# A change to a kernel

A Trainium2 kernel in raw Bass. Each change is traced through the code before it is run; then its result is given, and at the end why.

## The inputs

From the reference program:

~~~python
kernel_name = 'mk_seq_postln_d4_jaxref_r8_66d21c'
~~~

The reference program's inputs, by name, type and shape:

~~~text
L0_attn_tokens: float32 [8, 256, 128]
L0_attn_norm_w: float32 [128]
L0_attn_a: float32 [16, 64, 64]
L0_attn_b: float32 [16, 8, 64]
L0_attn_c: float32 [16, 64, 8]
L0_attn_skip: float32 [16, 8]
L0_attn_w_out: float32 [128, 128]
L0_attn_b_out: float32 [128]
L0_ffn_router_w: float32 [8, 128]
L0_ffn_w1: float32 [8, 128, 256]
L0_ffn_w2: float32 [8, 256, 128]
L1_attn_latent_queries: float32 [1, 64, 16, 8]
L1_attn_W_k: float32 [128, 128]
L1_attn_W_v: float32 [128, 128]
L1_attn_W_g: float32 [1024, 128]
L1_attn_W_p: float32 [128, 128]
L1_ffn_gate_w: float32 [64, 128]
L1_ffn_gate_bias: float32 [64]
L1_ffn_eg_w: float32 [64, 64, 128]
L1_ffn_eu_w: float32 [64, 64, 128]
L1_ffn_ed_w: float32 [64, 128, 64]
L1_ffn_sg_w: float32 [128, 128]
L1_ffn_su_w: float32 [128, 128]
L1_ffn_sd_w: float32 [128, 128]
L2_attn_Wq: float32 [128, 128]
L2_attn_Wk: float32 [128, 128]
L2_attn_Wv: float32 [128, 256]
L2_attn_Wg: float32 [128, 256]
L2_attn_Wgk: float32 [128, 4]
L2_attn_bgk: float32 [4]
L2_attn_Wo: float32 [256, 128]
L2_attn_gnorm_w: float32 [64]
L2_ffn_router_w: float32 [160, 128]
L2_ffn_expert_bias: float32 [160]
L2_ffn_w_gate: float32 [160, 64, 128]
L2_ffn_w_down: float32 [160, 128, 64]
L2_ffn_w_gate_shared: float32 [64, 128]
L2_ffn_w_down_shared: float32 [128, 64]
L3_attn_ln1_w: float32 [6, 128]
L3_attn_ln1_b: float32 [6, 128]
L3_attn_wq: float32 [6, 128, 128]
L3_attn_wk: float32 [6, 128, 128]
L3_attn_wv: float32 [6, 128, 128]
L3_attn_wo: float32 [6, 128, 128]
L3_attn_bo: float32 [6, 128]
L3_attn_ln2_w: float32 [6, 128]
L3_attn_ln2_b: float32 [6, 128]
L3_attn_w1: float32 [6, 128, 512]
L3_attn_w2: float32 [6, 512, 128]
L3_ffn_router_prob: float32 [4, 256, 4]
L3_ffn_norm_w: float32 [128]
L3_ffn_norm_b: float32 [128]
L3_ffn_q_w: float32 [128, 128]
L3_ffn_q_b: float32 [128]
L3_ffn_k_w: float32 [128, 128]
L3_ffn_k_b: float32 [128]
L3_ffn_v_w: float32 [128, 128]
L3_ffn_v_b: float32 [128]
L3_ffn_o_w: float32 [128, 128]
L3_ffn_o_b: float32 [128]
~~~

## The kernel

This version passes the check below. Parts that the changes do not touch are left out, as marked.

~~~python
from contextlib import ExitStack
import numpy as np
import concourse.bass as bass
from concourse import mybir
STAGES = '01234567'
F32 = mybir.dt.float32
BF16 = mybir.dt.bfloat16
F16 = mybir.dt.float16
ALU = mybir.AluOpType
ACT = mybir.ActivationFunctionType
AX = mybir.AxisListType
B, T, C = 8, 256, 128
N = B * T
P = 128
NT = N // P
NQ = 4
QW = N // NQ
LN_EPS = 1e-5
class Sems:
    def __init__(self, nc):
        self.nc, self.n, self.held = nc, 0, []
    def new(self, *names):
        out = []
        for name in names:
            guard = self.nc.semaphore(f"{name}_{self.n}")
            out.append(guard.__enter__())
            self.held.append((guard, out[-1]))
            self.n += 1
        return out if len(out) > 1 else out[0]
    def clear(self, first=0):
        nums = sorted(s.num for _, s in self.held[first:])
        run = 0
        for n in range(1, len(nums) + 1):
            if n == len(nums) or nums[n] != nums[n - 1] + 1:
                self.nc.gpsimd.sem_clear(range(nums[run], nums[n - 1] + 1))
                run = n
        self.nc.all_engine_barrier()
    def give_back(self):
        self.clear()
        for guard, _ in self.held:
            guard.__exit__(None, None, None)
# ... lines 42 to 48 stand in the diff
    G = NT // 4
    HT = NT // 2
    ps, ident = S.psum, S.ident
    with (nc.sbuf_tensor(f"ln_stat{S.sems.n}", [P, NT, 6], F32) as stats,
          nc.sbuf_tensor(f"ln_mv{S.sems.n}", [P, NT, 2], F32) as mv,
          nc.sbuf_tensor(f"ln_sd{S.sems.n}", [P, NT], F32) as std,
          nc.sbuf_tensor(f"ln_rs{S.sems.n}", [P, NT], F32) as rstd,
# ... lines 56 to 61 left out
        def _(pe):
            for g in range(G):
                for j in range(4):
                    i = 4 * g + j
                    last = nc.tensor.transpose(ps[:, g, j * C:(j + 1) * C], src[:, i * P:(i + 1) * P], ident[:])
                last.then_inc(rows_in, 1)
            if out is None:
                for g in range(G):
                    wait_normed(pe, g)
                    for j in range(4):
                        last = nc.tensor.transpose(ps[:, G + g, j * P:(j + 1) * P], rows[:, 4 * g + j, :], ident[:])
                    last.then_inc(back, 1)
# ... lines 74 to 117 left out
        def _(act):
            for h in range(2):
                half = slice(h * HT, (h + 1) * HT)
                act.wait_ge(aggr_s, h + 1)
                nc.scalar.activation(std[:, half], mv[:, half, 1], ACT.Sqrt, bias=S.eps_ap(eps)).then_inc(std_s, 1)
                g = 2 * h + 1
                act.wait_ge(shift_s, h + 1)
                for i in range(4 * g, 4 * g + 4):
# ... lines 126 to 133 stand in the diff
                    q = dst[:, g * QW:(g + 1) * QW]
                    if gain is None:
# ... lines 136 to 139 left out
        def _(engine):
            if pool is not None:
                pool(engine)
        @block.sync
        def _(sp):
            if sync is not None:
                sync(sp)
            if out is not None:
                rows_out = out.rearrange("b t c -> (b t) c").rearrange("(i p) c -> p i c", p=P)
                for g in range(G):
                    wait_normed(sp, g)
                    sp.dma_start(rows_out[:, 4 * g:4 * g + 4, :], rows[:, 4 * g:4 * g + 4, :]).then_inc(stored, 16)
                sp.wait_ge(stored, 16 * G)
def l0_attn(nc, S, A):
    NP, GP, K = 8, 4, 16
# ... lines 155 to 158 left out
    with ExitStack() as ctx:
        def sb(name, shape, dt=F32):
            return ctx.enter_context(nc.sbuf_tensor(name, shape, dt))
        rows = sb("rn_rows", [P, NT, C])
# ... lines 163 to 167 left out
        cols = sb("rn_cols", [P, 3])
# ... lines 169 to 184 left out
        block = ctx.enter_context(nc.Block(no_gpsimd_drain=True))
        at_hi, at_lo, c_hi, c_lo = [w_parts[:, n] for n in range(4)]
# ... lines 187 to 192 stand in the diff
            "rms_raw_up", "rms_base", "rms_sq", "rms_std", "rms_rstd", "rms_scaled", "rms_rows_up")
        xhi_s, xn_s, xlo_s, at_s, athi_s, atlo_s, bhi_s, b_s_done, chi_s, c_done = S.sems.new(
# ... lines 195 to 217 left out
        def _(sp):
# ... lines 219 to 231 left out
            for g in range(4):
# ... lines 233 to 237 left out
                            .then_inc(xs_got[g], 16)
# ... lines 239 to 244 stand in the diff
            pool.wait_ge(b_got, 16)
            nc.gpsimd.tensor_copy(b_s[:], b_w[:]).then_inc(bhi_s, 1)
            pool.wait_ge(bhi_s, 1)
            nc.gpsimd.tensor_tensor(b_s[32:64], b_w[32:64], b_s[32:64], ALU.subtract).then_inc(b_s_done, 1)
            pool.wait_ge(b_s_done, 1)
            pool.wait_ge(c_got, 16)
            nc.gpsimd.tensor_copy(c_hi, c_w[:]).then_inc(chi_s, 1)
            pool.wait_ge(chi_s, 1)
            nc.gpsimd.tensor_tensor(c_lo, c_w[:], c_hi, ALU.subtract).then_inc(c_done, 1)
# ... lines 254 to 416 left out
class Router:
    def __init__(self, nc, S, ctx, tag, E, EX, rows, w_router, top_k, score, weigh, bias=None, groups=None):
        def sb(name, shape, dt=F32):
            return ctx.enter_context(nc.sbuf_tensor(f"{tag}_{name}", shape, dt))
        self.nc, self.S, self.E, self.EX, self.rows, self.w_router, self.top_k = nc, S, E, EX, rows, w_router, top_k
# ... lines 422 to 436 stand in the diff
    def turned(self, n):
        h, c, q = self.turns[n]
# ... lines 439 to 451 stand in the diff
            if i % 2:
                last.then_inc(self.logits, 1)
        pe.wait_ge(self.score_s, NT // 2)
# ... lines 455 to 467 left out
        nc, ps, E = self.nc, self.S.psum, self.E
        halves = self.halves
# ... lines 470 to 496 left out
    def vector(self, dve):
        nc, ps, E, top_k = self.nc, self.S.psum, self.E, self.top_k
        sc, raw, comb = self.sc, self.raw, self.comb
        count = [0]
        def step(ins):
            count[0] += 1
            ins.then_inc(self.step_s, 1)
            dve.wait_ge(self.step_s, count[0])
        def choose(h, values, width, k, taken, into):
# ... lines 506 to 513 left out
            for i in tiles:
                last = nc.vector.match_replace(into[:, i, :], want[:, i, :], values[:, i, :], taken)
# ... lines 516 to 524 stand in the diff
                    last = nc.vector.tensor_tensor(raw[:, 2 * b:2 * b + 2, :],
                                                   ps[:, b, 0:2 * E].rearrange("p (i e) -> p i e", e=E),
                                                   self.bias_sb[:].unsqueeze(1).broadcast_to([P, 2, E]), ALU.add)\
                        .then_inc(self.score_s, 1)
                dve.wait_ge(self.score_s, 4 * h + 4)
# ... lines 530 to 536 stand in the diff
                step(nc.vector.tensor_tensor(self.gmask[:, half, :], self.replaced[:, half, 0:8], self.gsc[:, half, 0:8],
# ... lines 538 to 570 left out
        weights(1)
        for n in range(0, len(self.turns), 2):
# ... lines 573 to 579 stand in the diff
    NB = 3 if gated else 4
    ON_POOL = () if gated else ()
    ON_DVE = tuple(n for n in range(NQ) if n not in ON_POOL)
    ps = S.psum
    acc = [ps[:, n, :] for n in range(NQ)]
    gate_done, up_done, act_done, hu_done, hw_done, hi_done, lo_dve, lo_pool, down_done, split_hi, split_done, \
        split_start = S.sems.new(*(f"{tag}_{n}" for n in ("gate", "up", "act", "hu", "hw", "hi", "lo_dve", "lo_pool", "down",
# ... lines 587 to 592 stand in the diff
    comb = sb("comb", [P, UB, N], F32)
    stage = sb("stage", [P, UB, COLS], F32)
    w_hi, w_lo = sb("whi", [P, UB, COLS], F16), sb("wlo", [P, UB, COLS], F16)
# ... lines 596 to 616 left out
    def wait_low(engine, at, k):
        s, n = k // NQ, k % NQ
        lo, own = (lo_pool, ON_POOL) if n in ON_POOL else (lo_dve, ON_DVE)
        engine.wait_ge(lo, at(s, len(own), own.index(n) + 1))
# ... lines 621 to 633 stand in the diff
            with sp.Fori(0, U // UB - 1) as j:
                for s in range(UB):
                    sp.wait_ge(split_done, j * UB + (s + 1))
# ... lines 637 to 641 left out
        def _(pool):
# ... lines 643 to 648 left out
            def body(at, turn, first):
                for s in range(UB):
# ... lines 651 to 656 left out
                    nc.gpsimd.tensor_tensor(w_lo[:, s, :], stage[:, s, :], w_hi[:, s, :], ALU.subtract)\
                        .then_inc(split_done, 1)
                    for n in ON_POOL:
                        if not first or s > 0:
                            low(at, NQ * (s - 1) + n)
# ... lines 662 to 667 stand in the diff
            def product(out, cols, s, n):
                cut = slice(n * QW, (n + 1) * QW)
# ... lines 670 to 725 left out
        def _(dve):
# ... lines 727 to 731 left out
            def body(at, turn, first):
                for k in range(NQ * UB):
# ... lines 734 to 745 left out
                    if (n - 1) % NQ in ON_DVE and (not first or k >= 1):
                        low(at, k - 1)
# ... lines 748 to 766 stand in the diff
# ... lines 767 to 779 left out
def split_on(dve, sem, count, hi, lo, full):
    nc = dve.bass
    nc.vector.tensor_copy(hi, full).then_inc(sem, 1)
    dve.wait_ge(sem, count)
    return nc.vector.tensor_tensor(lo, full, hi, ALU.subtract)
def products(nc, out, lhs, rhs, first=True, last=True, skip=False):
# ... lines 786 to 789 left out
def l1_attn(nc, S, A):
    H, L, D, CH = 16, 64, 8, 128
    NCH = T // CH
    NP = H // 2
    VW = 2 * D + 2
# ... lines 795 to 807 stand in the diff
          nc.sbuf_tensor("la_athi", [P, B, NP, VW], F16) as at_hi,
          nc.sbuf_tensor("la_atlo", [P, B, NP, VW], F16) as at_lo,
          nc.sbuf_tensor("la_wT", [P, N], F32) as wT):
        def cols(a, n=P):
            return w_hi[:, a:a + n], w_lo[:, a:a + n]
# ... lines 813 to 833 stand in the diff
                        last = products(nc, ps[:, 2 * half + n, :], wk, (seen[0][:, cut], seen[1][:, cut]))
                    last.then_inc(k_up, 1)
                for b in range(B):
                    if b >= 4:
                        pe.wait_ge(done_s, b - 3)
                    for n in range(NCH):
                        last = products(nc, ps[n * L:(n + 1) * L, 4 + b % 4, 0:P], (seen[0][:, b, n], seen[1][:, b, n]),
                                        W_V)
                    last.then_inc(v_up, 1)
            @block.scalar
            def _(act):
                for b in range(B):
                    act.wait_ge(v_up, b + 1)
                    for n in range(NCH):
                        r = slice(n * L, (n + 1) * L)
                        last = nc.scalar.activation(v_hi[r, b, :, n, 0:2 * D],
                                                    ps[r, 4 + b % 4, 0:P].rearrange("p (c d) -> p c d", c=NP), ACT.Copy)
                    last.then_inc(v_high, 1)
            @block.vector
            def _(dve):
                for n in range(NCH):
                    r, other = slice(n * L, (n + 1) * L), slice((1 - n) * L, (2 - n) * L)
                    nc.vector.memset(v_hi[other, :, :, n, :], 0.0)
# ... lines 857 to 864 stand in the diff
                    for m, t in enumerate((kc, kr)):
# ... lines 866 to 885 left out
        s_up, mx_s, sub_s, exp_s, t_up, t_hi, t_lo, o_up, at_s, small = S.sems.new(
            *(f"lb_{n}" for n in ("s_up", "max", "sub", "exp", "t_up", "t_hi", "t_lo", "o_up", "at", "small")))
# ... lines 888 to 930 left out
            def _(act):
                def step(j, k):
                    if live(j, k - 1, B):
                        wait(act, t_up, j, k)
                        wait(act, o_up, j, k - 2)
                        nc.scalar.activation(pt_hi[:, (k - 1) % 2, :], turned, ACT.Copy).then_inc(t_hi, 1)
                    if live(j, k, B):
                        wait(act, sub_s, j, k + 1)
                        wait(act, t_up, j, k - 1)
                        nc.scalar.activation(e[:, k % 2, :], z[:, k % 2, :], ACT.Exp, scale=SC).then_inc(exp_s, 1)
                pipeline(act, B, 1, step)
# ... lines 942 to 981 left out
        g_up, mx_s, sub_s, exp_s, t_up, t_hi, t_lo, o_up, rec_s, row_s, w_up, w_out = S.sems.new(
            *(f"lc_{n}" for n in ("g_up", "max", "sub", "exp", "t_up", "t_hi", "t_lo", "o_up", "rec", "row", "w_up",
                                  "w_out")))
# ... lines 985 to 1024 left out
            def _(act):
                def step(j, k):
                    if live(j, k - 1, NT):
                        wait(act, t_up, j, k)
                        wait(act, o_up, j, k - 2)
                        nc.scalar.activation(et_hi[:, (k - 1) % 2, :], turned, ACT.Copy).then_inc(t_hi, 1)
                    if live(j, k, NT):
                        wait(act, sub_s, j, k + 1)
                        wait(act, t_up, j, k - 1)
                        nc.scalar.activation(e[:, k % 2, :], z[:, k % 2, :], ACT.Exp, scale=SC).then_inc(exp_s, 1)
                    if live(j, k - 3, NT):
                        wait(act, w_up, j, k - 2)
                        nc.scalar.activation(wT[:, bass.ds(j * (2 * P) + (k - 3) * P, P)], ps[:, 7, 0:P], ACT.Copy)\
                            .then_inc(w_out, 1)
                pipeline(act, NT, 3, step)
# ... lines 1040 to 1073 left out
            def _(dve):
                split_on(dve, wp_s, 1, wt_hi[:], wt_lo[:], wT[:]).then_inc(wp_s, 1)
                for n in range(NQ):
                    cut = slice(n * QW, (n + 1) * QW)
                    dve.wait_ge(y_up, n + 1)
                    nc.vector.tensor_tensor(S.rT[:, cut], S.xT[:, cut], ps[:, n, :], ALU.add)
            @block.tensor
            def _(pe):
                pe.wait_ge(wp_s, 2)
                for n in range(NQ):
                    cut = slice(n * QW, (n + 1) * QW)
                    products(nc, ps[:, n, :], W_P, (wt_hi[:, cut], wt_lo[:, cut])).then_inc(y_up, 1)
def l2_attn(nc, S, A):
    H, DK, DV = 4, 32, 64
    HV = H * DV
    TB = T // P
    PAIRS = 3 * P
    ps = S.psum
    WN = 2 * P + 2 * HV + H
    with ExitStack() as ctx:
        def sb(name, shape, dt):
            return ctx.enter_context(nc.sbuf_tensor(name, shape, dt))
        q_hi = sb("lg_qhi", [P, H, N], F16)
        q_lo = sb("lg_qlo", [P, H, N], F16)
        k_hi = sb("lg_khi", [P, N], F16)
# ... lines 1099 to 1104 left out
        ms = sb("lg_ms", [P, NT, H], F32)
# ... lines 1106 to 1125 stand in the diff
              nc.Block(no_gpsimd_drain=True) as block):
# ... lines 1127 to 1145 stand in the diff
                    products(nc, ps[:, 4 + n, :], W_K, x).then_inc(qk_up, 1)
# ... lines 1147 to 1166 left out
            def _(act):
# ... lines 1168 to 1175 left out
                for i in range(NT):
# ... lines 1177 to 1179 left out
                    nc.scalar.activation(gate[:, i, :], ps[:, a + 1, 0:HV], ACT.Silu).then_inc(v_high, 1)
                act.wait_ge(z_s, 1)
                nc.scalar.activation(e[:], za[:], ACT.Exp).then_inc(e_s, 1)
                act.wait_ge(e_s, 1)
# ... lines 1184 to 1191 stand in the diff
                for n in range(NQ):
                    cut = slice(n * QW, (n + 1) * QW)
                    dve.wait_ge(qk_hi, n + 1)
# ... lines 1195 to 1219 left out
        gs_up, sc_up, dec_s, exp_s, at_s, hi_s, lo_s, o_up, sq_s, og_s = S.sems.new(
            *(f"lh_{n}" for n in ("gs_up", "sc_up", "dec", "exp", "at", "hi", "lo", "o_up", "sq", "og")))
        U = 2 * H
# ... lines 1223 to 1321 left out
            def _(act):
                nc.scalar.activation(sd[:], ms[:], ACT.Sqrt, bias=S.eps_ap(1e-5), scale=1.0 / DV).then_inc(sd_s, 1)
                for n in range(NQ):
                    act.wait_ge(t_up, n + 1)
                    nc.scalar.activation(on_hi[:, n], ps[:, 2 * (n % 2):2 * (n % 2) + 2, :], ACT.Copy).then_inc(t_hi, 1)
# ... lines 1327 to 1362 left out
def l3_attn(nc, S, A):
# ... lines 1364 to 1370 stand in the diff
    ps = S.psum
# ... lines 1372 to 1380 stand in the diff
        rows, ke, v, kr, qt = (sb(f"lj_{n}", [P, N]) for n in ("rows", "ke", "v", "kr", "qt"))
# ... lines 1382 to 1385 left out
        block = ctx.enter_context(nc.Block(no_gpsimd_drain=True))
        y, x_hi, x_lo, xT = S.rT, S.x_hi, S.x_lo, S.xT
        in_rows, in_stats, in_aggr, in_log, in_rstd, in_normed, in_back, in_y, in_hi, in_lo = [
            S.sems.new(f"la_{n}", f"lb_{n}") for n in ("rows", "stats", "aggr", "log", "rstd", "normed", "back", "y", "hi", "lo")]
        in_shift = S.sems.new("la_shift")
        k_up, q_up, k_max, q_max, q_sub, k_exp, q_exp, v_up, kt_up, v_on, kt_on, q_sum, q_rec, q_on = S.sems.new(
            *(f"lk_{n}" for n in ("k_up", "q_up", "k_max", "q_max", "q_sub", "k_exp", "q_exp", "v_up", "kt_up", "v_on",
                                  "kt_on", "q_sum", "q_rec", "q_on")))
        c_up, c_on, qt_up, qt_on, w_up, k_recs, w_on, y_up, x_att = S.sems.new(
# ... lines 1395 to 1402 stand in the diff
        def turns():
# ... lines 1404 to 1422 left out
        STEP = dict(aT=0, ast=1, ars=2, ash=3, anm=4, abk=5, ay=6, alo=6, K=8, Q=8, kmax=8, qmax=8, qsub=9,
# ... lines 1424 to 1427 left out
                    split=(26, 29, 32))
# ... lines 1429 to 1457 stand in the diff
                    s, m = at
# ... lines 1459 to 1473 left out
                if layer == DEPTH - 1 and step == STEP["both"]:
                    pool.wait_ge(x_att, nth(layer, g))
# ... lines 1476 to 1481 stand in the diff
                top, low = home(g)
# ... lines 1483 to 1500 left out
                    last.then_inc(in_back[s], 1)
# ... lines 1502 to 1515 stand in the diff
                if step == STEP["Q"]:
# ... lines 1517 to 1557 left out
                if step == STEP["mix"]:
                    pe.wait_ge(in_lo[1], nth(layer, g))
                    pe.wait_ge(mix_low, layer + 1)
                    products(nc, top, (mix_hi[:], mix_lo[:]), x, last=False, skip=True)
                for k in range(FF):
# ... lines 1563 to 1575 stand in the diff
                            last.then_inc(down, 1)
# ... lines 1577 to 1583 stand in the diff
                at = norm_at(layer, step, "rs")
# ... lines 1585 to 1633 left out
                for k in range(FF):
                    if step == STEP[f"r{k}"]:
                        act.wait_ge(up[k], nth(layer, g))
# ... lines 1637 to 1643 stand in the diff
                at = norm_at(layer, step, "st")
# ... lines 1645 to 1713 left out
def l3_ffn(nc, S, A):
    H, DH, E = 8, 16, 4
    HG, QT = H // 4, T // E
    TB = T // P
# ... lines 1718 to 1733 stand in the diff
# ... lines 1734 to 1738 left out
# ... lines 1739 to 1767 stand in the diff
            S.sems.new(*(f"lq_{n}" for n in (
                "q_up", "k_up", "v_up", "q_hi", "k_hi", "q_lo", "k_lo", "v_on", "s_up", "max", "neg_hi", "neg", "neg_up",
                "neg_on", "t_up", "exp")))
        u_up, u_on, sums_up, logs_s, rec_s, o_s, o_hi_s, o_lo_s, y_up, y_on = S.sems.new(*(f"lq_{n}" for n in (
            "u_up", "u_on", "sums_up", "logs", "rec", "o", "o_hi", "o_lo", "y_up", "y_on")))
        block = ctx.enter_context(nc.Block(no_gpsimd_drain=True))
# ... lines 1774 to 1994 left out
def build(nc, A, out):
    S = State()
    S.sems = Sems(nc)
    S.eps = [1e-5, 1e-4, 1.0]
    with (nc.psum_tensor("ps", [P, 8, 512], F32) as ps,
          nc.sbuf_tensor("xT", [P, N], F32) as xT,
          nc.sbuf_tensor("rT", [P, N], F32) as rT,
          nc.sbuf_tensor("x_hi", [P, N], F16) as x_hi,
# ... lines 2003 to 2015 stand in the diff
            if k != STAGES[-1]:
                S.sems.give_back()
def layout(I):
    bf16 = mybir.dt.np(BF16)
    L = {}
# ... lines 2021 to 2055 left out
    L["m2_w"] = np.concatenate([ups(eg), downs(ed)], axis=2)
# ... lines 2057 to 2072 left out
    L["la_mask"] = np.tile(np.where(seen, 0.0, -1e30), (1, 8)).astype(bf16)
# ... lines 2074 to 2082 left out
    L["lg_norm"] = np.tile(I["L2_attn_gnorm_w"], 2)[:, None]
# ... lines 2084 to 2086 left out
    later = np.where(upto > 0, 0.0, -1e30).astype(bf16)
# ... lines 2088 to 2098 left out
    def first(w, n, both=False):
# ... lines 2100 to 2120 left out
def kernel(**inputs):
    import concourse.bacc as _bacc
    from concourse.bass_utils import run_bass_kernel_spmd as _run
    I = {k: np.asarray(v) for k, v in inputs.items()}
    L = layout(I)
    nc = _bacc.Bacc("TRN2", target_bir_lowering=False, num_devices=1)
    arrays, A = {}, {}
# ... lines 2128 to 2130 left out
        A[name] = nc.dram_tensor(f"in_{name}", a.shape, mybir.dt.from_np(a.dtype), kind="ExternalInput").ap()
    for name, rows in (("m0_shares", 8), ("m1_shares", 64), ("m2_shares", 160)):
        A[name] = nc.dram_tensor(name, (rows, N), F32).ap()
# ... lines 2134 to 2137 left out
~~~

## The check

Each version is built for the chip and then run in the instruction-level simulator with its race detector on. The run must end, and the outputs must be finite and agree with the reference within bounds. A version can fail by a data race, a semaphore race, a deadlock, NaN or inf, wrong values, a read of memory that it has not written, or a refusal by the build. The simulator fills memory that was never written with NaN and refuses most reads of bytes that still belong to an earlier tile.

## Change 1, to the kernel above

~~~diff
--- before.py
+++ after.py
@@ -42,7 +42,7 @@
         self.held = []
 class State:
     pass
-def layernorm_phase(nc, S, src, dst, eps=LN_EPS, gain=None, shift=None, out=None, sync=None, pool=None, ready=None):
+def layernorm_phase(nc, S, src, dst, eps=LN_EPS, gain=None, shift=None, out=None, sync=None, pool=None):
     rows_in, stats_s, aggr_s, std_s, rstd_s, shift_s, normed_dve, normed_act, back, stored, turned, high_s = S.sems.new(
         "ln_rows_in", "ln_stats", "ln_aggr", "ln_std", "ln_rstd", "ln_shift", "ln_normed_dve", "ln_normed_act",
         "ln_back", "ln_stored", "ln_turned", "ln_high")
@@ -126,8 +126,6 @@
                     last = nc.scalar.activation(rows[:, i, :], ps[:, g, i % 4 * C:(i % 4 + 1) * C], ACT.Identity,
                                                 bias=shifts[:, i:i + 1], scale=rstd[:, i:i + 1])
                 last.then_inc(normed_act, 1)
-            if ready is not None:
-                act.wait_ge(*ready)
             if out is None:
                 for g in range(G):
                     act.wait_ge(back, g + 1)
@@ -187,6 +185,8 @@
         norm_w, skip, b_out = cols[:, 0:1], cols[:, 1:2], cols[:, 2:3]
         id_got, idb_got, a_got, b_got, c_got, o_got = S.sems.new(
             "load_ident", "load_identb", "rnn_a_got", "rnn_b_got", "rnn_c_got", "rnn_o_got")
+        kept_got = S.sems.new("kept_got")
+        kept = [name for name in S.kept if not name.endswith(("_hi", "_lo"))]
         rows_got = [S.sems.new(f"load_rows{g}") for g in range(4)]
         xs_got = [S.sems.new(f"rnn_xs_got{g}") for g in range(4)]
         raw_up, base_s, sq_s, std_s, rstd_s, xr_s, rows_s = S.sems.new(
@@ -239,6 +239,9 @@
                 sp.wait_ge(xlo_s, g + 1)
                 for q in range(4):
                     sp.dma_start(xs_v[64:96, q, :, cut], lo_v[32 * q:32 * q + 32, :, cut]).then_inc(xs_got[g], 16)
+            for name in kept:
+                sp.dma_start(S.kept[name][:], A[name]).then_inc(kept_got, 16)
+            sp.wait_ge(kept_got, 16 * len(kept))
             sp.wait_ge(idb_got, 16)
         @block.gpsimd
         def _(pool):
@@ -422,15 +425,15 @@
         self.score, self.weigh, self.bias, self.groups = score, weigh, bias, groups
         self.chunks = [slice(c, min(c + P, EX)) for c in range(0, EX, P)]
         self.turns = [(h, c, q) for h in range(2) for c in range(len(self.chunks)) for q in range(2)]
-        self.wr, self.bias_sb = sb("w", [P, E]), sb("bias", [P, E])
+        self.wr, self.bias_sb = w_router, bias
         self.sc, self.raw, self.replaced = sb("sc", [P, NT, E + 8]), sb("raw", [P, NT, E]), sb("rep", [P, NT, E + 8])
         self.top, self.want = sb("top", [P, NT, 8]), sb("want", [P, NT, 8])
         self.gsc, self.gmask = sb("gsc", [P, NT, 16]), sb("gmask", [P, NT, 8])
         self.total, self.rec = sb("sum", [P, NT]), sb("rec", [P, NT])
         self.comb, self.combT = sb("comb", [P, NT, EX]), sb("combT", [P, len(self.chunks), N])
-        self.got, self.logits, self.score_s, self.step_s, self.biased, self.exp_s, self.weighed, self.scaled, \
+        self.logits, self.score_s, self.step_s, self.biased, self.exp_s, self.weighed, self.scaled, \
             self.comb_up, out_dve, out_act, self.stored = S.sems.new(
-                *(f"{tag}_{n}" for n in ("got", "logits", "score", "step", "biased", "exp", "weighed", "scaled",
+                *(f"{tag}_{n}" for n in ("logits", "score", "step", "biased", "exp", "weighed", "scaled",
                                          "comb_up", "comb_out_dve", "comb_out_act", "comb_stored")))
         self.comb_out = [out_dve, out_act]
         self.halves = [slice(0, NT // 2), slice(NT // 2, NT)]
@@ -439,13 +442,8 @@
         rows = self.chunks[c].stop - self.chunks[c].start
         at = (2 * h + q) * QW
         return self.combT[0:rows, c, at:at + QW], self.S.psum[0:rows, 4 + n % 4, :], self.rows[self.chunks[c], at:at + QW]
-    def sync(self, sp):
-        sp.dma_start(self.wr[:], self.w_router).then_inc(self.got, 16)
-        if self.bias is not None:
-            sp.dma_start(self.bias_sb[:], self.bias).then_inc(self.got, 16)
     def tensor(self, pe, seed):
         nc, ps, E = self.nc, self.S.psum, self.E
-        pe.wait_ge(self.got, 16 if self.bias is None else 32)
         for i in range(NT):
             last = nc.tensor.matmul(ps[:, i // 2, (i % 2) * E:(i % 2 + 1) * E], self.S.xT[:, i * P:(i + 1) * P],
                                     self.wr[:], start=True, stop=True)
@@ -516,9 +514,6 @@
             step(last)
         def scores(h):
             half = self.halves[h]
-            wide = self.bias_sb[:].unsqueeze(1).broadcast_to([P, NT // 2, E])
-            if self.bias is not None:
-                dve.wait_ge(self.got, 32)
             if self.score == "bias_sigmoid":
                 for b in range(4 * h, 4 * h + 4):
                     dve.wait_ge(self.logits, b + 1)
@@ -530,7 +525,8 @@
                 nc.vector.tensor_copy(self.total[:, half], raw[:, half, 0]).then_inc(self.biased, 1)
             elif self.score == "sigmoid_bias":
                 dve.wait_ge(self.score_s, 4 * h + 4)
-                step(nc.vector.tensor_tensor(raw[:, half, :], raw[:, half, :], wide, ALU.add))
+                step(nc.vector.tensor_tensor(raw[:, half, :], raw[:, half, :],
+                                             self.bias_sb[:].unsqueeze(1).broadcast_to([P, NT // 2, E]), ALU.add))
                 by_group = raw[:, half, :].rearrange("p i (g e) -> p i g e", g=8)
                 step(nc.vector.tensor_reduce(self.gsc[:, half, 0:8], by_group, AX.X, ALU.max))
                 choose(h, self.gsc, 8, self.groups, TAKEN, self.replaced[:, :, 0:16])
@@ -573,7 +569,7 @@
             out, turned, _ = self.turned(n)
             dve.wait_ge(self.comb_up, n + 1)
             nc.vector.tensor_copy(out, turned).then_inc(self.comb_out[0], 1)
-def experts_phase(nc, S, ctx, tag, weights, halves, func, gated, UB, route):
+def experts_phase(nc, S, ctx, tag, weights, halves, func, gated, UB, route, later=(), loads=()):
     U, _, COLS = weights.shape
     LAG = NQ
     HB = 2 * UB
@@ -587,6 +583,7 @@
                                                           "split_hi", "split", "split_start")))
     slot_got = [S.sems.new(f"{tag}_slot{s}") for s in range(UB)]
     comb_got = [S.sems.new(f"{tag}_comb_got{s}") for s in range(UB)]
+    loaded = S.sems.new(f"{tag}_loaded")
     x_hi, x_lo = S.x_hi, S.x_lo
     def sb(name, shape, dt):
         return ctx.enter_context(nc.sbuf_tensor(f"{tag}_{name}", shape, dt))
@@ -621,13 +618,14 @@
     with nc.Block(no_gpsimd_drain=True) as block:
         @block.sync
         def _(sp):
-            route.sync(sp)
             def spread(row, s):
                 many = 2 if halves else 1
                 sp.dma_start(comb[:, s, :], route.rows[bass.ds(row, many)].unsqueeze(0)
                              .broadcast_to([P // many, many, N])).then_inc(comb_got[s], 16)
             for s in range(UB):
                 sp.dma_start(stage[:, s, :], weights[s]).then_inc(slot_got[s], 16)
+            for dst, src in loads:
+                sp.dma_start(dst, src).then_inc(loaded, 16)
             sp.wait_ge(route.stored, 16 * len(route.turns))
             for s in range(1 if halves else 0, UB):
                 spread(2 * (s - 1) if halves else s // 2, s)
@@ -662,6 +660,14 @@
             each_body(pool, body)
             for n in ON_POOL:
                 low(fixed, NQ * (U - 1) + n)
+            if loads:
+                pool.wait_ge(loaded, 16 * len(loads))
+            for n, (full, hi, lo) in enumerate(later):
+                nc.gpsimd.tensor_copy(hi, full).then_inc(split_hi, 1)
+                pool.wait_ge(split_hi, U + n + 1)
+                nc.gpsimd.tensor_tensor(lo, full, hi, ALU.subtract).then_inc(split_done, 1)
+            if later:
+                pool.wait_ge(split_done, U + len(later))
         @block.tensor
         def _(pe):
             route.tensor(pe, open_sums)
@@ -748,19 +754,23 @@
             each_body(dve, body)
             if NQ - 1 in ON_DVE:
                 low(fixed, NQ * U - 1)
-def moe(nc, S, tag, E, weights, rows, halves, func, gated, UB, **routing):
+def moe(nc, S, tag, E, weights, rows, halves, func, gated, UB, later=(), loads=(), **routing):
     with ExitStack() as ctx:
         route = Router(nc, S, ctx, f"{tag}r", E, rows.shape[0], rows, **routing)
-        experts_phase(nc, S, ctx, tag, weights, halves, func, gated, UB, route)
+        experts_phase(nc, S, ctx, tag, weights, halves, func, gated, UB, route, later, loads)
 def l0_ffn(nc, S, A):
     moe(nc, S, "m0", 8, A["m0_w"], A["m0_shares"], False, ACT.Gelu, False, 4,
-        w_router=A["m0_router"], top_k=2, score="logits", weigh="softmax")
+        later=[tuple(S.kept[name + part][:] for part in ("_w", "_hi", "_lo")) for name in ("la", "lg")],
+        w_router=S.kept["m0_router"], top_k=2, score="logits", weigh="softmax")
 def l1_ffn(nc, S, A):
     moe(nc, S, "m1", 64, A["m1_w"], A["m1_shares"], True, ACT.Silu, True, 3,
-        w_router=A["m1_router"], top_k=6, score="sigmoid_bias", weigh=(1e-8, 1.0), bias=A["m1_bias"], groups=4)
+        w_router=S.kept["m1_router"], top_k=6, score="sigmoid_bias", weigh=(1e-8, 1.0), bias=S.kept["m1_bias"], groups=4)
 def l2_ffn(nc, S, A):
-    moe(nc, S, "m2", 160, A["m2_w"], A["m2_shares"], True, ACT.Silu, False, 3,
-        w_router=A["m2_router"], top_k=8, score="bias_sigmoid", weigh=(1e-9, 2.5), bias=A["m2_bias"])
+    first = [S.kept[name][:, 0, 0:12 * P] for name in ("lj_w", "lj_whi", "lj_wlo")]
+    loads = [(S.kept["lj_w"][:, 0, :], A["lj_w"][0])]
+    loads += [(S.kept[name][:], A[name]) for name in ("lj_cols", "lj_own", "lq_w", "lq_cols", "lq_vb", "lq_sel")]
+    moe(nc, S, "m2", 160, A["m2_w"], A["m2_shares"], True, ACT.Silu, False, 3, later=[first], loads=loads,
+        w_router=S.kept["m2_router"], top_k=8, score="bias_sigmoid", weigh=(1e-9, 2.5), bias=S.kept["m2_bias"])
 def pipeline(eng, n, lag, step, unroll=2, head=None):
     head = head or max(4, unroll)
     for k in range(head):
@@ -795,13 +805,8 @@
     SC = D ** -0.5
     ps = S.psum
     WN = 4 * P + H * L + NP * P
-    with (nc.sbuf_tensor("la_w", [P, WN], F32) as w,
-          nc.sbuf_tensor("la_whi", [P, WN], F16) as w_hi,
-          nc.sbuf_tensor("la_wlo", [P, WN], F16) as w_lo,
-          nc.sbuf_tensor("la_rope", [P, 2, NCH * L], F32) as rope,
-          nc.sbuf_tensor("la_mask", [P, 512], BF16) as mask,
-          nc.sbuf_tensor("la_own", [P, 2 * D], F32) as own,
-          nc.sbuf_tensor("la_khi", [P, B, NCH, L], F16) as k_hi,
+    w_hi, w_lo, rope, mask, own = (S.kept["la_" + n] for n in ("hi", "lo", "rope", "mask", "own"))
+    with (nc.sbuf_tensor("la_khi", [P, B, NCH, L], F16) as k_hi,
           nc.sbuf_tensor("la_klo", [P, B, NCH, L], F16) as k_lo,
           nc.sbuf_tensor("la_vhi", [P, B, NP, NCH, VW], F16) as v_hi,
           nc.sbuf_tensor("la_vlo", [P, B, NP, NCH, VW], F16) as v_lo,
@@ -813,21 +818,19 @@
         W_K, W_KR, W_V, W_P = (cols(n * P) for n in range(4))
         W_G = [cols(4 * P + n * 512, 512) for n in range(2)]
         Q = [cols(4 * P + H * L + n * P) for n in range(NP)]
-        got, parts_s, k_up, v_up, v_high, rope_s, done_s = S.sems.new(
-            "la_got", "la_parts", "la_kup", "la_vup", "la_vhigh", "la_rope", "la_kv")
+        got, k_up, v_up, v_high, rope_s, done_s = S.sems.new(
+            "la_got", "la_kup", "la_vup", "la_vhigh", "la_rope", "la_kv")
         with (nc.sbuf_tensor("la_kc", [P, 2, 512], F32) as kc,
               nc.sbuf_tensor("la_kr", [P, 2, 512], F32) as kr,
               nc.Block(no_gpsimd_drain=True) as block):
             seen = [x[:].rearrange("p (b n c) -> p b n c", b=B, n=NCH)[:, :, :, 0:L] for x in (S.x_hi, S.x_lo)]
             @block.sync
             def _(sp):
-                for dst, src in ((w[:], "la_w"), (rope[:], "la_rope"), (mask[:], "la_mask"), (own[:], "la_own"),
-                                 (at_hi[:], "la_ones_hi"), (at_lo[:], "la_zeros")):
+                for dst, src in ((at_hi[:], "la_ones_hi"), (at_lo[:], "la_zeros")):
                     sp.dma_start(dst, A[src]).then_inc(got, 16)
-                sp.wait_ge(got, 96)
+                sp.wait_ge(got, 32)
             @block.tensor
             def _(pe):
-                pe.wait_ge(parts_s, 2)
                 for half in range(2):
                     cut = slice(4 * half, 4 * half + 4)
                     for n, wk in enumerate((W_K, W_KR)):
@@ -857,8 +860,6 @@
                     nc.vector.memset(v_lo[other, :, :, n, :], 0.0)
                     nc.vector.memset(v_hi[r, :, :, n, 2 * D:VW], 1.0)
                     nc.vector.memset(v_lo[r, :, :, n, 2 * D:VW], 0.0)
-                dve.wait_ge(got, 96)
-                split_on(dve, parts_s, 1, w_hi[:], w_lo[:], w[:]).then_inc(parts_s, 1)
                 n = 0
                 for half in range(2):
                     dve.wait_ge(k_up, half + 1)
@@ -1106,20 +1107,13 @@
         g_hi = sb("lg_ghi", [P, B, TB, H], F16)
         g_lo = sb("lg_glo", [P, B, TB, H], F16)
         G = sb("lg_G", [P, TB, B, H], F32)
-        wo = sb("lg_wo", [P, 2, P], F32)
         wo_hi = sb("lg_wohi", [P, 2, P], F16)
         wo_lo = sb("lg_wolo", [P, 2, P], F16)
-        norm_w = sb("lg_norm", [P, 1], F32)
-        tri = sb("lg_tri", [P, 2 * PAIRS], F16)
-        mask = sb("lg_mask", [P, PAIRS], BF16)
-        got, zero_s, parts_s, qk_up, qk_hi, qk_lo, v_up, v_high, v_done, z_s, e_s, log_s, cum_s = S.sems.new(
-            *(f"lg_{n}" for n in ("got", "zero", "parts", "qk_up", "qk_hi", "qk_lo", "v_up", "v_high", "v_done", "z",
+        w_hi, w_lo, bgk, wo, norm_w, tri, mask = (S.kept["lg_" + n] for n in ("hi", "lo", "bgk", "wo", "norm", "tri", "mask"))
+        zero_s, qk_up, qk_hi, qk_lo, v_up, v_high, v_done, z_s, e_s, log_s, cum_s = S.sems.new(
+            *(f"lg_{n}" for n in ("zero", "qk_up", "qk_hi", "qk_lo", "v_up", "v_high", "v_done", "z",
                                   "e", "log", "cum")))
-        with (nc.sbuf_tensor("lg_w", [P, WN], F32) as w,
-              nc.sbuf_tensor("lg_whi", [P, WN], F16) as w_hi,
-              nc.sbuf_tensor("lg_wlo", [P, WN], F16) as w_lo,
-              nc.sbuf_tensor("lg_bgk", [P, H], F32) as bgk,
-              nc.sbuf_tensor("lg_z", [P, NT, H], F32) as z,
+        with (nc.sbuf_tensor("lg_z", [P, NT, H], F32) as z,
               nc.sbuf_tensor("lg_abs", [P, NT, H], F32) as za,
               nc.sbuf_tensor("lg_e", [P, NT, H], F32) as e,
               nc.sbuf_tensor("lg_l", [P, NT, H], F32) as lg,
@@ -1127,19 +1121,12 @@
             def cols(a, n):
                 return w_hi[:, a:a + n], w_lo[:, a:a + n]
             W_Q, W_K, W_V, W_G = cols(0, P), cols(P, P), cols(2 * P, HV + H), cols(2 * P + HV + H, HV)
-            @block.sync
-            def _(sp):
-                for dst, src in ((w[:], "lg_w"), (bgk[:], "lg_bgk"), (wo[:], "lg_wo"), (norm_w[:], "lg_norm"),
-                                 (tri[:], "lg_tri"), (mask[:], "lg_mask")):
-                    sp.dma_start(dst, A[src]).then_inc(got, 16)
-                sp.wait_ge(got, 96)
             @block.gpsimd
             def _(pool):
                 nc.gpsimd.memset(q_hi[:].rearrange("p h n -> p (h n)").bitcast(F32), 0.0).then_inc(zero_s, 1)
                 nc.gpsimd.memset(q_lo[:].rearrange("p h n -> p (h n)").bitcast(F32), 0.0).then_inc(zero_s, 1)
             @block.tensor
             def _(pe):
-                pe.wait_ge(parts_s, 2)
                 for n in range(NQ):
                     x = [t[:, n * QW:(n + 1) * QW] for t in (S.x_hi, S.x_lo)]
                     products(nc, ps[:, n, :], W_Q, x)
@@ -1184,8 +1171,6 @@
                 nc.scalar.activation(lg[:], e[:], ACT.Ln, bias=S.one).then_inc(e_s, 1)
             @block.vector
             def _(dve):
-                dve.wait_ge(got, 96)
-                split_on(dve, parts_s, 1, w_hi[:], w_lo[:], w[:]).then_inc(parts_s, 1)
                 nc.vector.tensor_scalar(wo[:], wo[:], norm_w[:, 0:1], None, ALU.mult).then_inc(log_s, 1)
                 dve.wait_ge(log_s, 1)
                 split_on(dve, log_s, 2, wo_hi[:], wo_lo[:], wo[:])
@@ -1364,7 +1349,6 @@
     DEPTH = A["lj_w"].shape[0]
     H, DH, FF = 8, 16, 4
     HG = 4 * H
-    WN = (4 + 3 * FF) * P
     LENGTH = 36
     SKEW = (0, 2, 10, 5)
     FIRST = tuple(sorted(range(NQ), key=lambda g: (SKEW[g], g)))
@@ -1372,9 +1356,9 @@
     with ExitStack() as ctx:
         def sb(name, shape, dt=F32):
             return ctx.enter_context(nc.sbuf_tensor(name, shape, dt))
-        x0, cols, own = sb("lj_x0", [P, N]), sb("lj_cols", [P, DEPTH, 5]), sb("lj_own", [P, P])
-        w = sb("lj_w", [P, 2, WN])
-        w_hi, w_lo = sb("lj_whi", [P, 2, 12 * P], F16), sb("lj_wlo", [P, 2, 12 * P], F16)
+        x0 = sb("lj_x0", [P, N])
+        w, w_hi, w_lo, cols, own = (S.kept["lj_" + n] for n in ("w", "whi", "wlo", "cols", "own"))
+        ahead = [S.kept["lq_" + n] for n in ("w", "whi", "wlo")]
         mix, mix_hi, mix_lo = sb("lj_mix", [P, P]), sb("lj_mixhi", [P, P], F16), sb("lj_mixlo", [P, P], F16)
         stats, mv = sb("lj_stat", [P, NT, 6]), sb("lj_mv", [P, NT, 2])
         logv, rstd, shift = sb("lj_logv", [P, NT]), sb("lj_rstd", [P, NT]), sb("lj_shift", [P, NT])
@@ -1395,8 +1379,9 @@
             *(f"ll_{n}" for n in ("c_up", "c_on", "qt_up", "qt_on", "w_up", "k_rec", "w_on", "y_up", "x_att")))
         up, h_high, h_low = [[S.sems.new(f"lm_{n}{k}") for k in range(FF)] for n in ("up", "high", "low")]
         down, x_ffn, x_both = S.sems.new("lm_down", "lm_x", "lm_x_both")
-        got, w_got0, w_got1, w_high, w_split, mix_up, mix_on, mix_high, mix_low = S.sems.new(
-            *(f"lw_{n}" for n in ("got", "got0", "got1", "high", "split", "mix_up", "mix_on", "mix_high", "mix_low")))
+        w_got0, w_got1, w_high, w_split, mix_up, mix_on, mix_high, mix_low = S.sems.new(
+            *(f"lw_{n}" for n in ("got0", "got1", "high", "split", "mix_up", "mix_on", "mix_high", "mix_low")))
+        ahead_high, ahead_low = S.sems.new("lq_w_high", "lq_w_low")
         w_got = (w_got0, w_got1)
         def nth(layer, g):
             return 4 * layer + FIRST.index(g) + 1
@@ -1429,29 +1414,32 @@
         LAST = FIRST[-1]
         @block.sync
         def _(sp):
-            sp.dma_start(w[:, 0, :], A["lj_w"][0]).then_inc(w_got[0], 16)
-            sp.dma_start(cols[:], A["lj_cols"]).then_inc(got, 16)
-            sp.dma_start(own[:], A["lj_own"]).then_inc(got, 16)
             for layer in range(1, DEPTH):
                 if layer >= 2:
                     sp.wait_ge(w_up, nth(layer - 2, LAST))
                     sp.wait_ge(mix_up, layer - 1)
-                    sp.wait_ge(w_split, 3 * (layer - 1))
+                    if layer >= 3:
+                        sp.wait_ge(w_split, 3 * (layer - 2))
                 sp.dma_start(w[:, layer % 2, :], A["lj_w"][layer]).then_inc(w_got[layer % 2], 16)
         @block.gpsimd
         def _(pool):
             def split(layer, n):
                 run = slice(4 * n * P, 4 * (n + 1) * P)
                 if n == 0:
-                    pool.wait_ge(w_got[layer % 2], 16 * (layer // 2 + 1))
+                    pool.wait_ge(w_got[layer % 2], 16 * ((layer + 1) // 2))
                     if layer >= 2:
                         pool.wait_ge(down, nth(layer - 2, LAST))
                 nc.gpsimd.tensor_copy(w_hi[:, layer % 2, run], w[:, layer % 2, run]).then_inc(w_high, 1)
-                pool.wait_ge(w_high, 3 * layer + n + 1)
+                pool.wait_ge(w_high, 3 * (layer - 1) + n + 1)
                 nc.gpsimd.tensor_tensor(w_lo[:, layer % 2, run], w[:, layer % 2, run], w_hi[:, layer % 2, run],
                                         ALU.subtract).then_inc(w_split, 1)
-            for n in range(3):
-                split(0, n)
+            def split_ahead(n):
+                run = slice(4 * n * P, min(4 * (n + 1), 25) * P)
+                nc.gpsimd.tensor_copy(ahead[1][:, run], ahead[0][:, run]).then_inc(ahead_high, 1)
+                pool.wait_ge(ahead_high, n + 1)
+                nc.gpsimd.tensor_tensor(ahead[2][:, run], ahead[0][:, run], ahead[1][:, run], ALU.subtract)\
+                    .then_inc(ahead_low, 1)
+            piece_n = 0
             for g, layer, step in turns():
                 at = norm_at(layer, step, "lo")
                 if at and 0 <= at[1] - at[0] < DEPTH:
@@ -1476,6 +1464,9 @@
                     nc.gpsimd.tensor_tensor(x0[:, cut(g)], xT[:, cut(g)], x0[:, cut(g)], ALU.add).then_inc(x_both, 1)
                 if layer + 1 < DEPTH and g == LAST and step in STEP["split"]:
                     split(layer + 1, STEP["split"].index(step))
+                if layer == DEPTH - 1 and step in STEP["split"][0:2] and piece_n < 7:
+                    split_ahead(piece_n)
+                    piece_n += 1
         @block.tensor
         def _(pe):
             for g, layer, step in turns():
@@ -1502,14 +1493,16 @@
                 if not 0 <= layer < DEPTH:
                     continue
                 if g == 0 and step == STEP["mixup"]:
-                    pe.wait_ge(w_got[layer % 2], 16 * (layer // 2 + 1))
+                    if layer > 0:
+                        pe.wait_ge(w_got[layer % 2], 16 * ((layer + 1) // 2))
                     for f in range(FF):
                         last = nc.tensor.matmul(top[:, 0:P], whole(layer, 4 + 2 * FF + f), whole(layer, 4 + FF + f),
                                                 start=(f == 0), stop=(f == FF - 1))
                     last.then_inc(mix_up, 1)
                 if step == STEP["K"]:
                     pe.wait_ge(in_lo[0], nth(layer, g))
-                    pe.wait_ge(w_split, 3 * layer + 1)
+                    if layer > 0:
+                        pe.wait_ge(w_split, 3 * (layer - 1) + 1)
                     if g == 0:
                         pe.wait_ge(mix_on, layer + 1)
                     products(nc, top, piece(layer, 1), x).then_inc(k_up, 1)
@@ -1563,13 +1556,15 @@
                     if step == STEP[f"u{k}"]:
                         if k == 0:
                             pe.wait_ge(in_lo[1], nth(layer, g))
-                            pe.wait_ge(w_split, 3 * layer + 2)
+                            if layer > 0:
+                                pe.wait_ge(w_split, 3 * (layer - 1) + 2)
                         else:
                             pe.wait_ge(h_low[k - 1], nth(layer, g))
                         products(nc, low, piece(layer, 4 + k), x).then_inc(up[k], 1)
                     if step == STEP[f"d{k}"]:
                         pe.wait_ge(h_low[k], nth(layer, g))
-                        pe.wait_ge(w_split, 3 * layer + 3)
+                        if layer > 0:
+                            pe.wait_ge(w_split, 3 * (layer - 1) + 3)
                         last = products(nc, top, piece(layer, 4 + FF + k), (h_hi[:, g, k, :], h_lo[:, g, k, :]),
                                         first=False, last=(k == FF - 1), skip=True)
                         if k == FF - 1:
@@ -1577,7 +1572,6 @@
         @block.scalar
         def _(act):
             nc.scalar.preload_act_table_set("natural_log_exp_and_others")
-            act.wait_ge(got, 32)
             for g, layer, step in turns():
                 top, low = home(g)
                 tiles = cut(g, 4)
@@ -1637,7 +1631,6 @@
                         nc.scalar.activation(h_hi[:, g, k, :], low, ACT.Relu).then_inc(h_high[k], 1)
         @block.vector
         def _(dve):
-            dve.wait_ge(got, 32)
             for g, layer, step in turns():
                 top, low = home(g)
                 tiles, pair = cut(g, 4), cut(g, 2)
@@ -1718,16 +1711,12 @@
     W32 = 32
     SC = C ** -0.5
     ps = S.psum
-    WT = (2 * HG + 1) * E + 5
-    WN = WT * P
     QUADS = B * HG
     PAIRS = 2 * QUADS
     with ExitStack() as ctx:
         def sb(name, shape, dt=F32):
             return ctx.enter_context(nc.sbuf_tensor(name, shape, dt))
-        w = sb("lq_w", [P, WN])
-        w_hi, w_lo = sb("lq_whi", [P, WN], F16), sb("lq_wlo", [P, WN], F16)
-        cols, v_b, sel = sb("lq_cols", [P, 2 + 2 * HG + E]), sb("lq_vb", [P, P]), sb("lq_sel", [P, P])
+        w_hi, w_lo, cols, v_b, sel = (S.kept["lq_" + n] for n in ("whi", "wlo", "cols", "vb", "sel"))
         ones = sb("lq_ones", [P, P], BF16)
         x2 = sb("lq_x2", [P, N])
         q_hi, q_lo, k_hi, k_lo = (sb(f"lq_{n}", [P, 2, HG, 2 * T], F16) for n in ("qhi", "qlo", "khi", "klo"))
@@ -1739,29 +1728,18 @@
         u_sb = sb("lq_u", [P, 2, HG, T])
         logs, rec, o = sb("lq_logs", [P, HG * T]), sb("lq_rec", [P, HG * T]), sb("lq_o", [P, HG * T])
         o_hi, o_lo = sb("lq_ohi", [P, HG * T], F16), sb("lq_olo", [P, HG * T], F16)
-        cols_got, w_got, rest_got, w_hi_s, w_lo_s = S.sems.new("lq_cols_got", "lq_w_got", "lq_rest_got", "lq_w_hi", "lq_w_lo")
-        def load(sp):
-            sp.dma_start(cols[:], A["lq_cols"]).then_inc(cols_got, 16)
-            sp.dma_start(w[:], A["lq_w"]).then_inc(w_got, 16)
-            sp.dma_start(v_b[:], A["lq_vb"]).then_inc(rest_got, 16)
-            sp.dma_start(sel[:], A["lq_sel"]).then_inc(rest_got, 16)
-            sp.wait_ge(rest_got, 32)
-        def split(pool):
-            nc.gpsimd.memset(v[:], 0.0)
+        cleared = S.sems.new("lq_cleared")
+        def clear(pool):
+            nc.gpsimd.memset(v[:], 0.0).then_inc(cleared, 1)
             nc.gpsimd.memset(ones[:], 1.0)
             nc.gpsimd.memset(neg_parts[:], 0.0)
-            pool.wait_ge(cols_got, 16)
             for n in range(E):
                 c = 2 + 2 * HG + n
                 quarter = [t[:].rearrange("p (b n t) -> p n b t", b=B, n=E)[:, n] for t in (x2, S.xT)]
                 nc.gpsimd.tensor_scalar(quarter[0], quarter[1], 2.0, cols[:, c:c + 1], ALU.mult, ALU.add)
-            pool.wait_ge(w_got, 16)
-            nc.gpsimd.tensor_copy(w_hi[:], w[:]).then_inc(w_hi_s, 1)
-            pool.wait_ge(w_hi_s, 1)
-            nc.gpsimd.tensor_tensor(w_lo[:], w[:], w_hi[:], ALU.subtract).then_inc(w_lo_s, 1)
+            pool.wait_ge(cleared, 1)
             nc.gpsimd.memset(v[:, :, :, :, DH:DH + 1], 1.0)
-            pool.wait_ge(w_lo_s, 1)
-        layernorm_phase(nc, S, S.xT, S.rT, gain=cols[:, 0:1], shift=cols[:, 1:2], sync=load, pool=split, ready=(cols_got, 16))
+        layernorm_phase(nc, S, S.xT, S.rT, gain=cols[:, 0:1], shift=cols[:, 1:2], pool=clear)
         def weight(n):
             return w_hi[:, n * P:(n + 1) * P], w_lo[:, n * P:(n + 1) * P]
         q_up, k_up, v_up, q_hi_s, k_hi_s, q_lo_s, k_lo_s, v_s, s_up, max_s, neg_hi_s, neg_s, neg_up, neg_on, t_up, exp_s = \
@@ -2003,13 +1981,31 @@
           nc.sbuf_tensor("x_lo", [P, N], F16) as x_lo,
           nc.sbuf_tensor("ident", [P, P], F32) as ident,
           nc.sbuf_tensor("identb", [P, P], BF16) as identb,
-          nc.sbuf_tensor("epsilons", [P, 3], F32) as epsilons):
+          nc.sbuf_tensor("epsilons", [P, 3], F32) as epsilons,
+          nc.sbuf_tensor("kept_m2_router", [P, 160], F32) as m2_router,
+          nc.sbuf_tensor("kept_m2_bias", [P, 160], F32) as m2_bias,
+          ExitStack() as early, ExitStack() as late):
+        S.kept = {"m2_router": m2_router, "m2_bias": m2_bias}
+        def keep(stack, *tiles):
+            for name, shape, dt in tiles:
+                S.kept[name] = stack.enter_context(nc.sbuf_tensor("kept_" + name, shape, dt))
+        keep(early, ("m0_router", [P, 8], F32), ("m1_router", [P, 64], F32), ("m1_bias", [P, 64], F32),
+             ("la_hi", [P, 2560], F16), ("la_lo", [P, 2560], F16), ("la_w", [P, 2560], F32), ("la_rope", [P, 2, P], F32),
+             ("la_mask", [P, 512], BF16), ("la_own", [P, 16], F32), ("lg_hi", [P, 772], F16), ("lg_lo", [P, 772], F16),
+             ("lg_w", [P, 772], F32), ("lg_bgk", [P, 4], F32), ("lg_wo", [P, 2, P], F32), ("lg_norm", [P, 1], F32),
+             ("lg_tri", [P, 768], F16), ("lg_mask", [P, 384], BF16))
         S.psum, S.xT, S.rT, S.ident, S.identb, S.epsilons = ps, xT, rT, ident, identb, epsilons
         S.x_hi, S.x_lo = x_hi, x_lo
         S.eps_ap = lambda e: epsilons[:, S.eps.index(e):S.eps.index(e) + 1]
         S.one = S.eps_ap(1.0)
         stages = [l0_attn, l0_ffn, l1_attn, l1_ffn, l2_attn, l2_ffn, l3_attn, l3_ffn]
         for k in STAGES:
+            if k == "5":
+                early.close()
+                keep(late, ("lj_w", [P, 2, 16 * P], F32), ("lj_whi", [P, 2, 12 * P], F16), ("lj_wlo", [P, 2, 12 * P], F16),
+                     ("lj_cols", [P, 6, 5], F32), ("lj_own", [P, P], F32), ("lq_w", [P, 25 * P], F32),
+                     ("lq_whi", [P, 25 * P], F16), ("lq_wlo", [P, 25 * P], F16), ("lq_cols", [P, 10], F32),
+                     ("lq_vb", [P, P], F32), ("lq_sel", [P, P], F32))
             stages[int(k)](nc, S, A)
             if k not in "56":
                 layernorm_phase(nc, S, rT, xT, out=out if k == STAGES[-1] else None)
~~~

### Trace

1. Hunks in order.
- `layernorm_phase`: `ready` and its ScalarE wait go.
- `l0_attn`: new semaphore `kept_got`; loads all of `S.kept` except names ending `_hi`/`_lo`.
- `Router`: `wr`, `bias_sb` become kept tiles; `got`, `sync` and their waits go.
- `experts_phase`: `later`, `loads`, semaphore `loaded`; Pool splits at the end on `split_hi`/`split_done`.
- `l1_attn`, `l2_attn`: weights come from `S.kept`; `parts_s` waits go.
- `l3_attn`: `w`, `w_hi`, `w_lo`, `cols`, `own` kept; layer 0 load and split go; counts shift; `split_ahead` for `lq`.
- `l3_ffn`: weights kept; Pool work becomes `clear`.
- `build`: stacks `early` and `late`, swapped at stage 5.

2. Kept load in `l0_attn`. At stage 0, `S.kept` holds the two m2 names plus the early ones. Those ending `_hi`/`_lo` are `la_hi`, `la_lo`, `lg_hi`, `lg_lo`. The rest number 2 + 17 − 4 = 15, and `sp.wait_ge(kept_got, 16 * len(kept))` waits for 240, the full total. The queue is SP, so no cast is allowed: `la_mask` and `lg_mask` are BF16 on both sides per `.astype(bf16)` for `la_mask`; `lg_tri` F16 was loaded by the removed code from the same array. The router and bias arrays fed `sb("w", [P, E])` and `sb("bias", [P, E])` by the same kind of plain DMA. The wait precedes block end, so later blocks see the data.

3. Do names in A match? The old loads used "la_w", "la_rope", "la_mask", "la_own", "lg_w", "lg_bgk", "lg_wo", "lg_norm", "lg_tri", "lg_mask", "m0_router", "m1_router", "m1_bias", "m2_router", "m2_bias". All agree with kept names. Shapes: `la_w` WN = 4·128 + 16·64 + 8·128 = 2560; rope NCH·L = 2·64 = 128; own 2·D = 16; `lg_w` WN = 256 + 512 + 4 = 772; PAIRS = 384, tri 768. All equal.

4. `experts_phase` loads on SP. The loop `for dst, src in loads` follows the stage loads and has one semaphore, waited by Pool at 16·7 = 112 for m2, the full total. The kept `late` tiles are allocated after `early.close()`. Could an in-flight access still touch the early bytes? Stage 4 ended its blocks and a layernorm phase followed, then `S.sems.give_back()` runs `all_engine_barrier`. Ordered.

5. `later` splits. For m0, `later` holds two triples of `la`, `lg`; after the loop `split_hi` should stand at U if each shared unit increments it once. `pool.wait_ge(split_hi, U + n + 1)` relies on one increment per unit; the increment line is left out, but `split_done` is waited on as `j * UB + (s + 1)`, one per unit. Who else waits on `split_done`? SP, at most U-ish values, and others only as ≥; the extra increments come after all U. Could a wait meant for unit increments be met by the extras? The extras follow on the same Pool queue and only raise the count, so no earlier threshold is met early.

6. Do the Pool operands fit? `la_w` is [P, 2560] F32, `la_hi` F16: copy then subtract, in the same form as the existing `w_lo` line. For m2, `first` slices `lj_w[:, 0, 0:1536]`, and the `lj_whi` slice has 12·128 = 1536. The load covers `lj_w[:, 0, :]`, 16·128 = 2048 columns, and the old WN was (4 + 12)·128 = 2048. Equal.

7. Router without `got`. `pe` now reads `wr` at once; the tile was loaded in stage 0 under `kept_got`. `self.bias_sb[:]` is only reached in `bias_sigmoid` and `sigmoid_bias`, both with a bias; moving `wide` avoids None in m0. `unsqueeze` on a slice is unchanged. `tensor_tensor` at half width is the old operand.

8. `l1_attn`. Removing `parts_s` also removed DVE's `wait_ge(got, 96)`, which covered `rope`, `mask`, `own` (now kept) and `at_hi`, `at_lo` (still loaded, SP waits 32 before the block ends). Do any later instructions in that same block touch `at_hi`? It is the attention output, used in the later block. The DVE lines shown go on to rope of `kc`, `kr`, and K/V work; the remaining lines are left out. `la_hi` is complete after m0, since Pool waits `split_done` U + 2.

9. `l2_attn`. `wo` is scaled in place by `norm_w` once per run: `nc.vector.tensor_scalar(wo[:], wo[:], ...)`, with `log_s` 1, then the split. No second use at a later stage is printed. `z` uses `bgk`, loaded. `S.kept` entries are handles that are sliced as before. `lg_zero` stays. `w` is gone, and no remaining printed line names it.

10. `l3_attn` loads. `w_got[layer % 2]`: layer 1 is the first on slot 1, wait 16·((1+1)//2) = 16. Layer 2: first on slot 0, 16·(3//2) = 16. Layer 3: second on slot 1, 16·2 = 32. Layer 4: 16·(5//2) = 32. Layer 5: 48. All match. `w_high`: layer 1, n = 0 waits 1; layer 2 waits 4. Consistent with layer 0 unsplit. `w_split` PE waits 3·(layer−1)+1, +2, +3 match.

11. SP reuse: layer 2 overwrites slot 0, holding layer 0. `w_up` and `mix_up` are waited on; the old wait was `w_split` ≥ 3, for layer 0's split, now done in stage 5. Layer 3 overwrites layer 1: waits `w_split` ≥ 3·(3−2) = 3, layer 1's three pieces. Correct; layer 5: 9, layers 1 to 3. The `w` columns read by PE directly are the `whole` ones, through `mix_up` and `w_up`, as before.

12. `w_got` for layer 0: PE skips it; `lj_w` slot 0 was loaded and waited on by Pool in stage 5. `lj_own` and `lj_cols` are waited on by the same 112. Pool ends the stage behind that wait, and the block end joins the engines.

13. Semaphore order on slots: DMA layer 1 and DMA layer 3 share `w_got[1]`; layer 3 is issued only after `w_split` ≥ 3, which follows the layer 1 arrival. Layer 2 and layer 4 share `w_got[0]`: layer 4 waits `w_split` ≥ 6, layers 1 and 2. Fine. No layer 0 DMA shares it now.

14. `split_ahead`. It fires at `layer == DEPTH - 1 and step in STEP["split"][0:2]`, with no test on `g`: 4 groups × 2 steps = 8 opportunities, capped at 7. Pieces: n = 0..5 take 512 columns to 3072; n = 6 takes 24·128 to 25·128. All 25 are covered, provided `turns` yields all four groups at steps 26 and 29 for the last layer. `lq_w` width: (2·2 + 1)·4 + 5 = 25. `ahead_low` has no wait on Pool's own final piece. Is the last `w_lo` write ordered with stage 7's PE read? Between them stand the block's end, a `give_back` barrier (clearing semaphores after k = 6), and the layernorm block. `Block(no_gpsimd_drain=True)` skips the Pool drain, so an ending Pool queue may not be complete.

15. Does that matter? `ahead_low` is incremented but nothing printed waits on it. Other Pool tails here are explicitly waited on: `pool.wait_ge(split_done, U + len(later))` and, before, `pool.wait_ge(w_lo_s, 1)`. The last piece comes at step 29 of the second-last or last group, and the `split` at later steps does not apply. In-order Pool execution per core lets later instructions start without joining other cores, but each core finishes its own share in order. A later Pool instruction whose completion is consumed downstream would cover `ahead` only by queue order, and the skill states GpSimd queues are strict FIFO per Q7.

16. Is there such a consumer? `x_both` is incremented by a Pool `tensor_tensor` at step "both" for every group, and the DVE/PE side waiting on it lies in left-out lines. `FIRST` is 0, 1, 3, 2 by skew, so LAST is group 2 with skew 10: its steps 26, 29 run 8 to 10 ticks after group 0's. The piece at LAST step 29 would be the eighth, so piece 6 falls at LAST step 26. Stage 7 is a different block, with `sem_clear` on Pool and a barrier between, so `ahead_low` is cleared by a Pool-issued `sem_clear` with no wait on its last increment.

17. Would the clear race with `ahead_low`'s last increment? The clear follows the all-group end of the block, when LAST's "both" add has completed if something waits on `x_both`; completion of an instruction later than piece 6 would imply piece 6's share done. For `zero_s` in l2, the waits are left out. `in_lo`-like Pool increments are waited on by PE.

18. `l3_ffn` `clear`. Pool memsets `v`, waits `cleared` ≥ 1, then memsets the ones columns: ordered. The `ones`, `neg_parts`, and `x2` writes had been followed by `pool.wait_ge(w_lo_s, 1)`, which came after them in the queue. Now the queue's tail is `memset(v[..DH])` with no wait, in a layernorm block. Formerly that same memset was issued before the `w_lo_s` wait, also uncovered itself. The `x2` and `neg_parts` writes now rest on `cleared`, which precedes them. So does anything order `x2` against its stage 7 readers in the next block?

19. `neg_parts`, `ones` and `x2` are consumed in the next block by PE or DVE. `x2` is four large strided Pool `tensor_scalar` operations issued after the memset that signals `cleared`; the wait on `cleared` comes after them in the queue but can be met without them. Whether the layernorm block drains Pool is on a left-out line; the ending of the block still joins engines. ScalarE's `ready` wait is replaced by stage 5's wait on `lq_cols`.

20. Space: early tiles: `la_hi`, `la_lo` 10240 bytes, `la_w` 10240, `lg` 3088 + 3088, tri 1536, rope, wo and mask 1024 each, mask 768, and routers 544, about 32.6 KB, coexisting with m1's pools (UB = 3, `comb` 24 KB, comb/raw per router). The late set: `lj_w` 16384, whi+wlo 12288, `lq_w` 12800, hi+lo 12800, others about 1.3 KB, about 55.6 KB, beside m2, where E = 160: sc, rep 10752 each, raw 10240, comb and combT. The total needs tile sizes left out, so it is not formed.

21. Weighing. Counts, names, shapes and slot reuse close. The riskiest accesses are the unwaited Pool tails: piece 6 of `split_ahead` (closed by later Pool work only, if at all) and `x2`/`ones` in `clear`, where the removed `pool.wait_ge(w_lo_s, 1)` was the last join. If the layernorm block drains Pool at its end, nothing remains of the second; that line is not printed. The block join favours a pass. Space beside m2 is the other open point. The forecast is a pass, with a Pool-tail data race as the next likeliest result.

Verdict before the run: it passes the check (chance of passing: 62 in 100).

### Result

The version failed with a semaphore race.

~~~text
SemaphoreRace: Pool (I-23428) clears semaphore 110:lq_w_low_322 from 7 to 0 but is not ordered after these increments of it, which may then land after it:
  Pool (I-18118) (incremented it to 7)
~~~

## Trying a fix

Pool (I-18118) raised semaphore 110, `lq_w_low_322`, to 7; Pool (I-23428) then cleared it without being ordered after that increment. The name belongs to `ahead_low`, and 7 is the last `split_ahead` piece. Step 17 weighed this clear and took later Pool work to cover it. `split_ahead` waits only on `ahead_high`, so the subtract's `.then_inc(ahead_low, 1)` is counted by no printed wait. `give_back` puts `sem_clear` before its barrier, and queue order on Pool is not completion. A repair can make Pool wait for 7 before its block ends; after the loop, one wait covers all pieces and joins `lq_wlo` for stage 7. `clear` in `l3_ffn` likewise lost its closing join: its last `memset` gets an increment and a wait.

~~~diff
--- before.py
+++ after.py
@@ -1468,4 +1468,5 @@
                     split_ahead(piece_n)
                     piece_n += 1
+            pool.wait_ge(ahead_low, 7)
         @block.tensor
         def _(pe):
@@ -1739,5 +1740,6 @@
                 nc.gpsimd.tensor_scalar(quarter[0], quarter[1], 2.0, cols[:, c:c + 1], ALU.mult, ALU.add)
             pool.wait_ge(cleared, 1)
-            nc.gpsimd.memset(v[:, :, :, :, DH:DH + 1], 1.0)
+            nc.gpsimd.memset(v[:, :, :, :, DH:DH + 1], 1.0).then_inc(cleared, 1)
+            pool.wait_ge(cleared, 2)
         layernorm_phase(nc, S, S.xT, S.rT, gain=cols[:, 0:1], shift=cols[:, 1:2], pool=clear)
         def weight(n):
~~~

The wait for 7 counts every `ahead_low` increment, so the clear comes after the last one. It cannot block: the message shows 7 reached, and the pieces precede the wait on Pool. `cleared` gets exactly two increments, the first waited on before the second. No tile or semaphore is added. The remaining risk is a fault hidden behind this one, in stage 7 or in an unprinted reader of the kept tiles; a pass is the likelier result. Chance of passing: 85 in 100.

The patched version passed the check.

The run confirms that the wait for 7 cures the race: the clear now follows the last `ahead_low` increment. The patched version was not run on a chip. The change keeps its whole purpose; Pool gives up leaving its block before the last subtract completes and, in `clear`, before the last `memset` completes. A wait at the end of `split_ahead` would also serve (not run). The `cleared` hunk was not tested alone, so its need is not proven; the readers of `x2` and whether the layernorm block drains Pool are on left-out lines.

## Why change 1 failed

The rule comes from the message: a clear must be ordered after every increment it wipes, and `clear` issues `sem_clear` before `all_engine_barrier()`. In the old kernel the `lq` split ran in `split`, where `pool.wait_ge(w_lo_s, 1)` counted the subtract's increment.

On a chip the Trainium skill's PSUM page says the sequencer waits only for dispatch of earlier engine instructions. A late increment could therefore leave a 1 in a semaphore given back for reuse. Whether the subtract could still be running then is not shown (not run).

The trace in hindsight. Step 17 went wrong. Step 16 had stated the fault, "cleared by a Pool-issued `sem_clear` with no wait on its last increment". Step 17 then dismissed it "if something waits on `x_both`", a wait never shown, and the "both" adds, at step 22, come before piece 6. Step 21 leaned on the same work when it called piece 6 "closed by later Pool work only"; that work comes earlier, and the message shows that it did not order the clear after the increment.

The layernorm and the barrier that steps 14 and 16 name do stand before stage 7's reads, but neither stands before the clear: `if k not in "56"` skips the closing layernorm for stage 6, and `clear` puts `sem_clear` before `all_engine_barrier()`.

Step 18 said the `x2` and `neg_parts` writes "now rest on `cleared`, which precedes them". Raised by the first memset alone, it covers none of them, as step 19 said of `x2`. The old `w_lo_s` wait did follow those writes, so that suspicion was fair. No run shows it failing, and the patched version adds `pool.wait_ge(cleared, 2)` behind them.

Step 15 put the last piece "at step 29 of the second-last or last group"; by the skews it falls at the last group's step 26, as step 16 found. Step 16's "8 to 10 ticks after group 0's" is 10 by `SKEW`.

Step 20's "about 1.3 KB" is 1696 bytes: 120 + 512 + 40 + 512 + 512. The late set is then 55968 bytes, not its "about 55.6 KB".

To carry over. For every semaphore that is cleared, check that the clear is ordered after each of its increments. A wait for the final count, itself ordered before the clear, is one way to do it. Read whether the barrier stands before or after that clear.
